# Group-normalised three-direction convolutional GRU scan with combining projection and residual

A Trainium2 kernel in raw Bass, and a series of changes to it. Each change is traced through the code, then its result is given.

The kernel group-normalises eight images, scans them with a convolutional GRU in three directions, and adds a combining projection to the input. Weights, inputs and states are scaled and split into fp16 `HI` and `LO` parts; TensorE multiplies the parts into PSUM banks, while ScalarE and VectorE do the gates, the blends and the splits. The gpsimd queue computes the `LO` parts of the first four weight units, and the sync queue loads the inputs and stores the chunks. An `opening` starts the three directions; `blocks` then runs the unrolled steps, a `Fori` loop and the last two steps. Each queue is written by hand, and counted semaphores such as `w_lo_done`, `x_hi_done`, `h_done` and `y_summed` order the engines.

## The inputs

The reference program's inputs, by name, type and shape:

~~~text
x: float32 [8, 128, 32, 32]
L0_conv_wih_d: float32 [384, 128]
L0_conv_whh_d: float32 [384, 128]
L0_conv_cw_d: float32 [128, 128, 3]
L0_conv_cb_d: float32 [128]
L0_conv_wih_u: float32 [384, 128]
L0_conv_whh_u: float32 [384, 128]
L0_conv_cw_u: float32 [128, 128, 3]
L0_conv_cb_u: float32 [128]
L0_conv_wih_l: float32 [384, 128]
L0_conv_whh_l: float32 [384, 128]
L0_conv_cw_l: float32 [128, 128, 3]
L0_conv_cb_l: float32 [128]
L0_conv_wih_r: float32 [384, 128]
L0_conv_whh_r: float32 [384, 128]
L0_conv_cw_r: float32 [128, 128, 3]
L0_conv_cb_r: float32 [128]
L0_conv_w_comb: float32 [128, 512]
L0_conv_b_comb: float32 [128]
~~~

## The kernel

This version passes the check below. Parts that the changes do not touch are left out, as marked.

~~~python
import concourse.bass as bass
import concourse.mybir as mybir
B, C, H, W = 8, 128, 32, 32
GROUPS = 32
GROUP_C = C // GROUPS
LINE = W
STEPS = H
COLS = B * LINE
PAD = LINE + 2
SPACE = H * W
DIRS = 3
GATES = 3
TAPS = 3
DIR_BLOCKS = 2 * GATES + TAPS
BLOCKS = DIRS + DIRS * DIR_BLOCKS
SETS = 2 * DIRS + 1
EPS = 1e-5
ACT_SCALE = 512.0
W_TOP = 2.0 ** 14
LEAST_SUM = 2.0 ** -100
HI, LO = 0, 1
COMB = DIRS
OUT_COLS = 512
STAT_ROWS = OUT_COLS // W
STATS_B = SPACE // OUT_COLS
CHUNK_ROWS = OUT_COLS // (B * W)
CHUNKS = H // CHUNK_ROWS
STORE_CHUNKS = 2
CONV_BANK = (0, 1, 1)
STORE_ROWS = STORE_CHUNKS * CHUNK_ROWS
RING = 6
COMB_SET = SETS - 1
ACT_IMAGES = (1, 4)
STRIP_COLS = 8
FRAME, STRIP, SECOND, CORE = range(4)
SET_GROUPS = ((0, 4), (4, SETS))
UNROLLED = 15
FRONT_WARM, CHAIN_WARM, TURN_WARM, LAST_WARM = 12, 4, 2, 7
class Cells:
    def __init__(self, rows, cols):
        self.rows, self.cols = slice(*rows), slice(*cols)
    def meets(self, rows, cols):
        return (self.rows.start < rows.stop and rows.start < self.rows.stop
                and self.cols.start < cols.stop and cols.start < self.cols.stop)
def ring_pieces(i):
    lo, end, width = 2 * i, H - 2 * i, W - 2 * i
    columns = [Cells((lo, end), (col, col + 1)) for col in (width - 1, width - 2)]
    rows = [Cells((row, row + 1), (0, width - 2)) for row in (lo, end - 1, lo + 1, end - 2)]
    return columns + rows
RINGS = H // 4
FIRST_ROWS = [Cells((row, row + 1), (0, W)) for row in (0, H - 1, 1, H - 2)]
FIRST_COLS = [Cells((2, H - 2), (col, col + 1)) for col in (W - 1, W - 2)]
SECOND_RING = ring_pieces(1)
AHEAD_PIECES = FIRST_ROWS + FIRST_COLS + SECOND_RING[0:3]
# ... lines 55 to 60 left out
SPLIT_IN_BLOCK = pieces_of_blocks()
PIECES = AHEAD_PIECES + [cells for block in sorted(SPLIT_IN_BLOCK) for cells in SPLIT_IN_BLOCK[block]]
def pieces_until(rows, cols):
    return max(n + 1 for n, cells in enumerate(PIECES) if cells.meets(rows, cols))
POOL_UNITS = ("in 0", "rec 0", "conv 0", "in 1")
DVE_UNITS = ("conv 1", "rec 1", "in 2", "conv 2", "rec 2", "comb")
UNITS = POOL_UNITS + DVE_UNITS
COMB_BLOCK = UNROLLED - 1, 2
SECOND_ON_ACT = {(1, 2): (6,), (2, 0): (7,), (2, 1): (4,), (2, 2): (5,)}
SECOND_ON_DVE = {(1, 1): (0,), (1, 2): (1,), (2, 0): (2,), (2, 1): (3,)}
CORE_ON_ACT = {(3,0): (0,), (3,1): (1,), (3,2):(2,), (4,0): (3,), (4,1):(4,), (4,2):(5,), (5,1):(6,), (5,2):(7,)}
CORE_ON_DVE = {}
def images_of(table):
    return tuple(b for block in sorted(table) for b in table[block])
NORMED_ON_DVE = ((0, 1, 2, 3, 4), (0, 1, 2, 3, 4, 5), images_of(SECOND_ON_DVE), images_of(CORE_ON_DVE))
NORMED_ON_ACT = ((5, 6, 7), (6, 7), images_of(SECOND_ON_ACT), images_of(CORE_ON_ACT))
def part_of(cells):
    if cells.rows.stop <= 4 or cells.rows.start >= H - 4:
        return FRAME
    if cells.cols.start >= W - STRIP_COLS:
        return STRIP
    return SECOND if cells.rows.stop <= 8 or cells.rows.start >= H - 8 else CORE
def normed_until(part, tables):
    return sum(len(table) for table in tables[0:part + 1])
def build(nc, x_d, w_d, bias_d, out_d):
    from contextlib import ExitStack
    f32, f16, i32 = mybir.dt.float32, mybir.dt.float16, mybir.dt.int32
    ALU, ACT = mybir.AluOpType, mybir.ActivationFunctionType
    with ExitStack() as ctx:
        def sb(name, shape, dt):
            return ctx.enter_context(nc.sbuf_tensor(name, shape, dt))
        def sem(name):
            return ctx.enter_context(nc.semaphore(name))
        def per_dir(name):
            return [sem(f"{name}_{k}") for k in range(DIRS)]
# ... lines 96 to 139 left out
        def bank(name):
            return ctx.enter_context(nc.psum_tensor(name, [C, 512], f32))
        rz_bank = [bank(f"rz_bank_{k}") for k in range(DIRS)]
        n_bank = [bank(f"n_bank_{k}") for k in range(DIRS)]
        conv_bank = [bank(f"conv_bank_{i}") for i in range(2)]
        y_bank = [rz_bank[0], n_bank[0], rz_bank[1], n_bank[1], conv_bank[0], conv_bank[1]]
        peak_bank = [conv_bank[0], n_bank[2]]
        avg_bank, var_bank = conv_bank[1], rz_bank[0]
        w_loaded = [sem(f"w_loaded_{k}") for k in range(DIRS + 1)]
        bias_loaded = sem("bias_loaded")
        x_loaded = [sem(f"x_loaded_{b}") for b in range(B)]
        pool_built = sem("pool_built")
        sides_zero = sem("sides_zero")
        stats_done = sem("stats_done")
        aggr_done = sem("aggr_done")
        act_stats = sem("act_stats")
        act_moments = sem("act_moments")
        mean_avg = sem("mean_avg")
        dve_chain = sem("dve_chain")
        top_done = sem("top_done")
        inverse_done = sem("inverse_done")
        descale_done = sem("descale_done")
        spread_done = sem("spread_done")
        var_avg = sem("var_avg")
        var_eps = sem("var_eps")
        pow_done = sem("pow_done")
        x_factor = sem("x_factor")
        x_normed = sem("x_normed")
        x_normed_act = sem("x_normed_act")
        x_hi_done = sem("x_hi_done")
        x_lo_done = sem("x_lo_done")
        x_col_done = sem("x_col_done")
        sum_done = sem("sum_done")
        sums_turned = sem("sums_turned")
        peak_done = sem("peak_done")
        peak_spread = sem("peak_spread")
        scale_done = sem("scale_done")
        w_hi_done = sem("w_hi_done")
        w_scaled = sem("w_scaled")
# ... lines 179 to 198 left out
        def line(k, step):
            return step if k == 0 else step * -1 + (STEPS - 1)
        def lagged(t, j, lag):
            return (j - lag) % DIRS, t + (j - lag) // DIRS
        def exists(step, last=STEPS - 1):
            return not isinstance(step, int) or 0 <= step <= last
        def is_first(step):
            return isinstance(step, int) and step == 0
        def blocks(eng, block, start):
            for t in range(1, UNROLLED):
                for j in range(DIRS):
                    if (t, j) >= start:
                        block(t, j)
            with eng.Fori(UNROLLED, STEPS - 1) as t:
                for j in range(DIRS):
                    block(t, j)
            for t in (STEPS - 1, STEPS):
                for j in range(DIRS):
                    block(t, j)
        def ahead(eng, *operands):
            for x in operands:
                if isinstance(x, int):
                    continue
                if isinstance(x, bass.AP):
                    eng.lower_ap(x)
                else:
                    eng.compute_val(x)
        def context_lines(k, s, part):
            return ctx_store[:, k, line(k, s), part, :, :].rearrange("p l b -> p (l b)")
        def w_block(part, k, n):
            return w_parts[:, part, DIRS + k * DIR_BLOCKS + n, :]
        def gate_scale(k):
            return descale[:, 2 * k:2 * k + 1]
        def residual(c):
            return x32[:, :, c * CHUNK_ROWS:(c + 1) * CHUNK_ROWS, :].rearrange("p b h w -> p b (h w)")
        def conv_scale(k):
            return descale[:, 2 * k + 1:2 * k + 2]
        def edges(ap):
            return ap.rearrange("p (g r) w -> p g (r w)", r=4)[:, 0:H // 4:H // 4 - 1, :]
        def strip(ap):
            return ap[:, 4:H - 4, W - STRIP_COLS:W]
        def second(ap):
            return ap.rearrange("p (g r) w -> p g r w", r=4)[:, 1:H // 4 - 1:H // 4 - 3, :, 0:W - STRIP_COLS]
        def core(ap):
            return ap[:, 8:H - 8, 0:W - STRIP_COLS]
        def piece(ap, part, cells):
            if cells.rows.stop - cells.rows.start == 1:
                line_of = ap[:, part, cells.rows.start, cells.cols, :]
            else:
                line_of = ap[:, part, cells.rows, cells.cols.start, :]
            return line_of.rearrange("p l (e o) -> p e l o", o=2)
        def piece_in(ap, cells):
            if cells.rows.stop - cells.rows.start == 1:
                return ap[:, :, cells.rows.start, cells.cols, :]
            return ap[:, :, cells.rows, cells.cols.start, :]
        def unit_blocks(unit):
            kind, *k = UNITS[unit].split()
            if kind == "comb":
# ... lines 257 to 260 left out
        def merged(ap):
            return ap.rearrange("p n c -> p (n c)")
        block = ctx.enter_context(nc.Block())
        @block.sync
        def _(sp):
            def load_weights(k):
                lo, hi = (DIRS + k * DIR_BLOCKS, DIRS + (k + 1) * DIR_BLOCKS) if k != COMB else (0, DIRS)
                sp.dma_start(w32[:, lo:hi, :], w_d[:, lo * C:hi * C].rearrange("p (n c) -> p n c", c=C)) \
                    .then_inc(w_loaded[k], 16)
            load_weights(0)
            load_weights(1)
            for b in range(B):
                sp.dma_start(x32[:, b, :, :], x_d[b, :, :, :]).then_inc(x_loaded[b], 16)
            for k in (2, COMB):
                load_weights(k)
            sp.dma_start(biases[:], bias_d).then_inc(bias_loaded, 16)
            whole = CHUNKS // STORE_CHUNKS - 1
            for n in range(whole):
                sp.wait_ge(y_summed, STORE_CHUNKS * (n + 1))
                sp.dma_start(out_d[:, :, n * STORE_ROWS:(n + 1) * STORE_ROWS, :]
                             .rearrange("b c h w -> c b (h w)"), y_sb[:, n, :, :]) \
                    .then_inc(y_stored, 16)
            for part in range(STORE_CHUNKS):
                c = STORE_CHUNKS * whole + part
                sp.wait_ge(y_summed, c + 1 + (CHUNK_ROWS - 1 if c == CHUNKS - 1 else 0))
                sp.dma_start(out_d[:, :, c * CHUNK_ROWS:(c + 1) * CHUNK_ROWS, :].rearrange("b c h w -> c b (h w)"),
                             y_sb[:, whole, :, part * CHUNK_ROWS * W:(part + 1) * CHUNK_ROWS * W]) \
                    .then_inc(y_stored, 16)
            sp.wait_ge(y_stored, 16 * (whole + STORE_CHUNKS))
        @block.gpsimd
        def _(pool):
            nc.gpsimd.memset(minus_half[:], -0.5)
            nc.gpsimd.memset(group_avg[:], 1.0 / GROUP_C).then_inc(pool_built, 1)
            groups = group_avg[:].rearrange("p (g c) -> p g c", g=GROUPS)
            pool.wait_ge(pool_built, 1)
            nc.gpsimd.affine_select(out=groups, in_=groups, compare_op=ALU.is_ge, fill=0.0, base=0,
                                    pattern=[[-GROUP_C, GROUPS], [0, GROUP_C]],
                                    channel_multiplier=1).then_inc(pool_built, 1)
            pool.wait_ge(pool_built, 2)
            nc.gpsimd.affine_select(out=groups, in_=groups, compare_op=ALU.is_ge, fill=0.0,
                                    base=GROUP_C - 1, pattern=[[GROUP_C, GROUPS], [0, GROUP_C]],
                                    channel_multiplier=-1).then_inc(pool_built, 1)
            nc.gpsimd.memset(ones[:], 1.0)
            nc.gpsimd.memset(unit_diag[:], 1.0).then_inc(pool_built, 1)
            pool.wait_ge(pool_built, 4)
            nc.gpsimd.affine_select(out=unit_diag[:], in_=unit_diag[:], compare_op=ALU.is_ge, fill=0.0, base=0,
                                    pattern=[[-1, C]], channel_multiplier=1).then_inc(pool_built, 1)
            pool.wait_ge(pool_built, 5)
            nc.gpsimd.affine_select(out=unit_diag[:], in_=unit_diag[:], compare_op=ALU.is_ge, fill=0.0, base=0,
                                    pattern=[[1, C]], channel_multiplier=-1).then_inc(pool_built, 1)
            for k in range(DIRS):
                nc.gpsimd.memset(context[k][:, 0:PAD:PAD - 1, :], 0.0).then_inc(sides_zero, 1)
            pool.wait_ge(scale_done, 1)
            for unit in range(len(POOL_UNITS)):
                n, lo, hi = unit_blocks(unit)
                nc.gpsimd.tensor_tensor(out=w_scaled32[:, unit, :], in0=merged(w32[:, lo:hi, :]),
                                        in1=w_scale[:, n:n + 1].to_broadcast([C, GATES * C]), op=ALU.mult) \
                    .then_inc(w_scaled, 1)
                pool.wait_ge(w_scaled, unit + 1)
                pool.wait_ge(w_hi_done, unit + 1)
                nc.gpsimd.tensor_tensor(out=merged(w_parts[:, LO, lo:hi, :]), in0=w_scaled32[:, unit, :],
                                        in1=merged(w_parts[:, HI, lo:hi, :]), op=ALU.subtract) \
                    .then_inc(w_lo_pool, 1)
            pool.wait_ge(var_eps, 1)
            nc.gpsimd.tensor_tensor(out=x_scale[:], in0=gvar[:], in1=minus_half[:], op=ALU.pow) \
                .then_inc(pow_done, 1)
        @block.scalar
        def _(act):
            act.wait_ge(pool_built, 1)
            nc.scalar.activation(first_sigmoid[:], minus_half[:, 0:1], ACT.Sigmoid)
            moments = [0]
            def moment(instruction):
                moments[0] += 1
                instruction.then_inc(act_moments, 1)
                act.wait_ge(act_moments, moments[0])
            def magnitude_sums(k):
                act.wait_ge(w_loaded[k], 16)
                for n, lo, hi in WEIGHT_SETS[2 * k:2 * k + 2]:
                    nc.scalar.activation(magnitudes[:, lo:hi, :], w32[:, lo:hi, :], ACT.Abs,
                                         accum_out=abs_sum[:, n:n + 1]).then_inc(sum_done, 1)
            def image_moments(b):
                i = ACT_IMAGES.index(b)
                act.wait_ge(x_loaded[b], 16)
                moment(nc.scalar.activation(summed[:, 2 * i, :, :], x32[:, b, :, :], ACT.Identity,
                                            accum_out=image_sum[:, i:i + 1]))
                moment(nc.scalar.activation(minus_mean[:, i:i + 1], image_sum[:, i:i + 1], ACT.Copy,
                                            scale=-1.0 / SPACE))
                nc.scalar.activation(meanvar[:, b, 0:1], minus_mean[:, i:i + 1], ACT.Copy, scale=-1.0) \
                    .then_inc(act_stats, 1)
                moment(nc.scalar.activation(summed[:, 2 * i + 1, :, :], x32[:, b, :, :], ACT.Square,
                                            bias=minus_mean[:, i:i + 1], accum_out=square_sum[:, i:i + 1]))
                nc.scalar.activation(meanvar[:, b, 1:2], square_sum[:, i:i + 1], ACT.Copy, scale=1.0 / SPACE) \
                    .then_inc(act_stats, 1)
            def weights_hi(unit):
                n, lo, hi = unit_blocks(unit)
                act.wait_ge(scale_done, 1 if n < SET_GROUPS[0][1] else 2)
                nc.scalar.activation(w_parts[:, HI, lo:hi, :], w32[:, lo:hi, :], ACT.Copy,
                                     scale=w_scale[:, n:n + 1]).then_inc(w_hi_done, 1)
            def normalise(b, cells):
                act.wait_ge(x_factor, 1)
                nc.scalar.activation(cells(x_norm[:, b // 2, :, :, b % 2]), cells(x32[:, b, :, :]), ACT.Identity,
                                     bias=x_shift[:, b:b + 1], scale=x_scale[:, b:b + 1]) \
                    .then_inc(x_normed_act, 1)
            def x_hi(cells):
                act.wait_ge(x_normed, normed_until(part_of(cells), NORMED_ON_DVE))
                act.wait_ge(x_normed_act, normed_until(part_of(cells), NORMED_ON_ACT))
                nc.scalar.activation(piece(x_rows, HI, cells), piece_in(x_norm, cells), ACT.Copy) \
                    .then_inc(x_hi_done, 1)
            magnitude_sums(0)
            magnitude_sums(1)
            image_moments(ACT_IMAGES[0])
            for unit in range(2):
                weights_hi(unit)
            image_moments(ACT_IMAGES[1])
            for unit in range(2, UNITS.index("in 2")):
                weights_hi(unit)
            for k in (2, COMB):
                magnitude_sums(k)
            for b in NORMED_ON_ACT[FRAME]:
                normalise(b, edges)
            for cells in FIRST_ROWS:
                x_hi(cells)
            act.wait_ge(bias_loaded, 16)
            act.wait_ge(sides_zero, DIRS)
            def gates(k, s):
                act.wait_ge(rz_ready[k], s + 1)
                if is_first(s):
                    nc.scalar.activation(rz[k][:, 1, :], rz_bank[k][:, COLS:2 * COLS],
# ... lines 389 to 392 left out
            def new_value(k, s):
                if is_first(s):
                    act.wait_ge(n_ready[k], 1)
                    nc.scalar.activation(nval[k][:], n_bank[k][:, 0:COLS], ACT.Tanh,
                                         scale=gate_scale(k)).then_inc(n_done[k], 1)
                else:
                    act.wait_ge(npre_done[k], s)
                    nc.scalar.activation(nval[k][:], npre[k][:], ACT.Tanh).then_inc(n_done[k], 1)
            def hidden(k, s):
                act.wait_ge(conv_ready[k], s + 1)
                nc.scalar.activation(hval[k][:], conv_bank[CONV_BANK[k]][:, 0:COLS], ACT.Tanh,
                                     bias=biases[:, k:k + 1], scale=conv_scale(k)).then_inc(h_done[k], 1)
            def context_hi(k, s):
                act.wait_ge(ctx_done[k], s + 1)
                nc.scalar.activation(context_lines(k, s, HI), context[k][:].rearrange("p l b -> p (l b)"),
                                     ACT.Copy, scale=ACT_SCALE).then_inc(ctx_hi_done[k], 1)
            def hidden_hi(k, s):
                act.wait_ge(h_done[k], s + 1)
                nc.scalar.activation(h_parts[k][:, HI, :], hval[k][:], ACT.Copy, scale=ACT_SCALE) \
                    .then_inc(h_hi_done[k], 1)
# ... lines 413 to 435 left out
            def opening():
                gates(0, 0)
                new_value(0, 0)
                gates(1, 0)
                new_value(1, 0)
                weights_hi(UNITS.index("in 2"))
                normalise(6, strip)
                normalise(7, strip)
                hidden(0, 0)
                hidden_hi(0, 0)
                x_hi(FIRST_COLS[0])
                weights_hi(UNITS.index("conv 2"))
                hidden(1, 0)
                hidden_hi(1, 0)
                gates(0, 1)
                x_hi(FIRST_COLS[1])
                gates(2, 0)
                new_value(2, 0)
                weights_hi(UNITS.index("rec 2"))
                new_value(0, 1)
                context_hi(2, 0)
                gates(1, 1)
                x_hi(SECOND_RING[0])
                context_hi(0, 1)
                x_hi(SECOND_RING[1])
                hidden(2, 0)
                hidden_hi(2, 0)
                x_hi(SECOND_RING[2])
            opening()
            blocks(act, steps, (1, 1))
            for c in range(CHUNKS):
                nc.scalar.activation(residual(c), residual(c), ACT.Identity,
                                     bias=biases[:, DIRS:DIRS + 1]).then_inc(x_biased, 1)
        @block.vector
        def _(dve):
            chained = [0]
            def chain(instruction):
                chained[0] += 1
                instruction.then_inc(dve_chain, 1)
                dve.wait_ge(dve_chain, chained[0])
            counted = [0]
            def image_stats(b):
                dve.wait_ge(x_loaded[b], 16)
                for i in range(STATS_B):
                    rows = slice(i * STAT_ROWS, (i + 1) * STAT_ROWS)
                    nc.vector.bn_stats(out=stats[:, b, i, :],
                                       in_=x32[:, b, rows, :].rearrange("p h w -> p (h w)")) \
                        .then_inc(stats_done, 1)
                counted[0] += STATS_B
                dve.wait_ge(stats_done, counted[0])
                nc.vector.bn_aggr(out=meanvar[:, b, :], in_=stats[:, b, :, :].rearrange("p i s -> p (i s)")) \
                    .then_inc(aggr_done, 1)
            def spread():
                dve.wait_ge(mean_avg, 1)
                chain(nc.vector.tensor_tensor(out=dev[:], in0=meanvar[:, :, 0], in1=avg_bank[:, 0:B],
                                              op=ALU.subtract))
                chain(nc.vector.tensor_tensor(out=dev[:], in0=dev[:], in1=dev[:], op=ALU.mult))
                nc.vector.tensor_tensor(out=dev[:], in0=dev[:], in1=meanvar[:, :, 1],
                                        op=ALU.add).then_inc(spread_done, 1)
                nc.vector.tensor_copy(gmean[:], avg_bank[:, 0:B])
            def variance():
                dve.wait_ge(var_avg, 1)
                nc.vector.tensor_scalar(gvar[:], var_bank[:, 0:B], EPS, ACT_SCALE ** -2, ALU.add,
                                        ALU.mult).then_inc(var_eps, 1)
            def shift():
                dve.wait_ge(pow_done, 1)
                nc.vector.scalar_tensor_tensor(x_shift[:], gmean[:], -1.0, x_scale[:],
                                               ALU.mult, ALU.mult).then_inc(x_factor, 1)
            def normalise(b, cells):
                nc.vector.tensor_scalar(cells(x_norm[:, b // 2, :, :, b % 2]), cells(x32[:, b, :, :]),
                                        gmean[:, b:b + 1], x_scale[:, b:b + 1],
                                        ALU.subtract, ALU.mult).then_inc(x_normed, 1)
            lo_count = [0]
            def x_lo(cells):
                lo_count[0] += 1
                dve.wait_ge(x_hi_done, lo_count[0])
                nc.vector.tensor_tensor(out=piece(x_rows, LO, cells), in0=piece_in(x_norm, cells),
                                        in1=piece(x_rows, HI, cells),
                                        op=ALU.subtract).then_inc(x_lo_done, 1)
            def weights_lo(unit):
                n, lo, hi = unit_blocks(unit)
                dve.wait_ge(w_hi_done, unit + 1)
                nc.vector.scalar_tensor_tensor(merged(w_parts[:, LO, lo:hi, :]), merged(w32[:, lo:hi, :]),
                                               w_scale[:, n:n + 1], merged(w_parts[:, HI, lo:hi, :]),
                                               ALU.mult, ALU.subtract).then_inc(w_lo_done, 1)
            def sets_peak(n):
                sets = SET_GROUPS[n][1] - SET_GROUPS[n][0]
                dve.wait_ge(sums_turned, n + 1)
                chain(nc.vector.tensor_reduce(peak[n][0:sets, :], peak_bank[n][0:sets, 0:C],
                                              mybir.AxisListType.X, ALU.max))
                nc.vector.tensor_scalar(peak_diag[n][0:sets, 0:sets], unit_diag[0:sets, 0:sets],
                                        peak[n][0:sets, :], LEAST_SUM, ALU.mult, ALU.max) \
                    .then_inc(peak_done, 1)
            def weight_scales(n):
                sets = slice(*SET_GROUPS[n])
                count = sets.stop - sets.start
                dve.wait_ge(peak_spread, n + 1)
                nc.vector.tensor_scalar(pow2[:, sets].bitcast(i32), peak_bank[n][:, C:C + count].bitcast(i32),
                                        0x7F800000, None, ALU.bitwise_and).then_inc(top_done, 1)
                if n == 1:
                    x_lo(FIRST_ROWS[1])
                dve.wait_ge(top_done, n + 1)
                nc.vector.reciprocal(w_scale[:, sets], pow2[:, sets]).then_inc(inverse_done, 1)
                nc.vector.tensor_scalar(descale[:, sets], pow2[:, sets], 1.0 / (W_TOP * ACT_SCALE), None,
                                        ALU.mult).then_inc(descale_done, 1)
                if n == 1:
                    x_lo(FIRST_ROWS[2])
                dve.wait_ge(inverse_done, n + 1)
                nc.vector.tensor_scalar(w_scale[:, sets], w_scale[:, sets], W_TOP, None, ALU.mult) \
                    .then_inc(scale_done, 1)
            image_stats(0)
            sets_peak(0)
            weight_scales(0)
            for b in (2, 3, 5, 6, 7):
                image_stats(b)
            spread()
            weights_lo(UNITS.index("conv 1"))
            variance()
            sets_peak(1)
            weights_lo(UNITS.index("rec 1"))
            shift()
            for b in NORMED_ON_DVE[FRAME]:
                normalise(b, edges)
# ... lines 559 to 563 left out
            normalise(NORMED_ON_DVE[STRIP][2], strip)
            def lines(ap):
                return ap.rearrange("p (l b) -> p l b", b=B)
            def blend(k, s):
                zh, z = rz[k][:, 0, :], rz[k][:, 1, :]
                dve.wait_ge(n_done[k], s + 1)
                if is_first(s):
                    dve.wait_ge(sig_done[k], 1)
                    nc.vector.scalar_tensor_tensor(context[k][:, 1:1 + LINE, :], lines(z), 1.0, lines(nval[k][:]),
                                                   ALU.subtract, ALU.mult, reverse0=True).then_inc(ctx_done[k], 1)
                else:
                    nc.vector.scalar_tensor_tensor(nval[k][:], z, 1.0, nval[k][:], ALU.subtract,
# ... lines 576 to 579 left out
            def reset_hidden(k, s):
                dve.wait_ge(sig_done[k], s + 1)
                dve.wait_ge(n_ready[k], s + 1)
                nc.vector.scalar_tensor_tensor(npre[k][:], n_bank[k][:, COLS:2 * COLS], gate_scale(k),
                                               rz[k][:, 0, :], ALU.mult, ALU.mult).then_inc(rh_done[k], 1)
            def context_hi(k, s):
                dve.wait_ge(ctx_done[k], s + 1)
                nc.vector.tensor_scalar(context_lines(k, s, HI), context[k][:].rearrange("p l b -> p (l b)"),
                                        ACT_SCALE, None, ALU.mult).then_inc(ctx_hi_done[k], 1)
            def context_lo(k, s):
                dve.wait_ge(ctx_hi_done[k], s + 1)
                nc.vector.scalar_tensor_tensor(
                    context_lines(k, s, LO), context[k][:].rearrange("p l b -> p (l b)"), ACT_SCALE,
                    context_lines(k, s, HI), ALU.mult, ALU.subtract).then_inc(ctx_lo_done[k], 1)
            def tanh_argument(k, s):
                dve.wait_ge(rh_done[k], s)
                nc.vector.scalar_tensor_tensor(npre[k][:], n_bank[k][:, 0:COLS], gate_scale(k),
                                               npre[k][:], ALU.mult, ALU.add).then_inc(npre_done[k], 1)
            def hidden_lo(k, s):
                dve.wait_ge(h_hi_done[k], s + 1)
                nc.vector.scalar_tensor_tensor(h_parts[k][:, LO, :], hval[k][:], ACT_SCALE,
                                               h_parts[k][:, HI, :], ALU.mult,
                                               ALU.subtract).then_inc(h_lo_done[k], 1)
            def z_times_h(k):
                nc.vector.tensor_tensor(out=rz[k][:, 0, :], in0=rz[k][:, 1, :], in1=hval[k][:], op=ALU.mult)
            def steps(t, j):
                now, nxt, before = lagged(t, j, 0), lagged(t, j, -1), lagged(t, j, 1)
                if exists(now[1]):
                    ahead(dve, now[1] + 1, context_lines(*now, HI), context_lines(*now, LO))
                    blend(*now)
                if isinstance(t, int):
                    for cells in SPLIT_IN_BLOCK.get((t, j), ()):
                        x_lo(cells)
                    for b in SECOND_ON_DVE.get((t, j), ()):
                        normalise(b, second)
                    for b in CORE_ON_DVE.get((t, j), ()):
                        normalise(b, core)
                    if (t, j) == COMB_BLOCK:
                        weights_lo(UNITS.index("comb"))
                if exists(nxt[1]):
                    reset_hidden(*nxt)
                if exists(now[1]):
                    context_lo(*now)
                if exists(nxt[1]):
# ... lines 624 to 628 left out
            def opening():
                blend(0, 0)
                context_hi(0, 0)
                blend(1, 0)
                context_lo(0, 0)
                context_hi(1, 0)
                context_lo(1, 0)
                normalise(3, strip)
                normalise(4, strip)
                normalise(5, strip)
                hidden_lo(0, 0)
                weights_lo(UNITS.index("in 2"))
                x_lo(FIRST_COLS[0])
                hidden_lo(1, 0)
                weights_lo(UNITS.index("conv 2"))
                reset_hidden(0, 1)
                tanh_argument(0, 1)
                x_lo(FIRST_COLS[1])
                blend(2, 0)
                z_times_h(0)
                blend(0, 1)
                context_lo(2, 0)
                weights_lo(UNITS.index("rec 2"))
                reset_hidden(1, 1)
                context_lo(0, 1)
                tanh_argument(1, 1)
                x_lo(SECOND_RING[0])
                x_lo(SECOND_RING[1])
                hidden_lo(2, 0)
                z_times_h(1)
                x_lo(SECOND_RING[2])
            dve.wait_ge(sides_zero, DIRS)
            opening()
            blocks(dve, steps, (1, 1))
            def sum_rows(c, first, end):
                start = c % STORE_CHUNKS * CHUNK_ROWS
                nc.vector.scalar_tensor_tensor(
                    y_sb[:, c // STORE_CHUNKS, :, (start + first) * W:(start + end) * W],
                    y_bank[(c + first) % RING][:, 0:(end - first) * W * B].rearrange("p (s b) -> p b s", b=B),
                    descale[:, COMB_SET:COMB_SET + 1],
                    x32[:, :, c * CHUNK_ROWS + first:c * CHUNK_ROWS + end, :].rearrange("p b h w -> p b (h w)"),
                    ALU.mult, ALU.add).then_inc(y_summed, 1)
            for c in range(CHUNKS - 1):
                dve.wait_ge(y_ready, c + 1)
                dve.wait_ge(x_biased, c + 1)
                sum_rows(c, 0, CHUNK_ROWS)
            dve.wait_ge(x_biased, CHUNKS)
            for row in range(CHUNK_ROWS):
                dve.wait_ge(y_ready, CHUNKS + row)
                sum_rows(CHUNKS - 1, row, row + 1)
        @block.tensor
        def _(pe):
            def lines(ap):
                return ap.rearrange("p (l b) -> p l b", b=B)
            def turn_sums(n):
                first, end = SET_GROUPS[n]
                pe.wait_ge(sum_done, end)
                nc.tensor.matmul(peak_bank[n][0:end - first, 0:C], abs_sum[:, first:end], unit_diag[:],
                                 start=True, stop=True).then_inc(sums_turned, 1)
            def spread_peaks(n):
                first, end = SET_GROUPS[n]
                pe.wait_ge(peak_done, n + 1)
                nc.tensor.matmul(peak_bank[n][:, C:C + end - first], ones[0:end - first, :],
                                 peak_diag[n][0:end - first, 0:end - first], start=True, stop=True) \
                    .then_inc(peak_spread, 1)
            def warm(products):
                for _ in range(products):
                    nc.tensor.matmul(rz_bank[2][:], w_block(HI, 0, 0),
                                     merged(w_parts[:, HI, DIRS:DIRS + OUT_COLS // C, :]),
                                     start=True, stop=True, skip_group_check=True)
# ... lines 699 to 702 left out
            warm(FRONT_WARM)
            pe.wait_ge(aggr_done, B - len(ACT_IMAGES))
            pe.wait_ge(act_stats, 2 * len(ACT_IMAGES))
            nc.tensor.matmul(avg_bank[:, 0:B], group_avg[:], meanvar[:, :, 0],
                             start=True, stop=True).then_inc(mean_avg, 1)
            warm(CHAIN_WARM)
            pe.wait_ge(spread_done, 1)
            nc.tensor.matmul(var_bank[:, 0:B], group_avg[:], dev[:],
                             start=True, stop=True).then_inc(var_avg, 1)
            turn_sums(1)
            warm(TURN_WARM)
            spread_peaks(1)
            warm(CHAIN_WARM)
            pe.wait_ge(x_factor, 1)
            warm(LAST_WARM)
            def passes(out, k, n, parts, hi_or_lo, start=False, stop=False):
                last = nc.tensor.matmul(out, w_block(HI, k, n), parts(hi_or_lo), start=start,
                                        stop=stop and hi_or_lo == LO, skip_group_check=True)
                if hi_or_lo == HI:
                    last = nc.tensor.matmul(out, w_block(LO, k, n), parts(HI), start=False, stop=False,
                                            skip_group_check=True)
                return last
            def unit_ready(unit):
                if unit in POOL_UNITS:
                    pe.wait_ge(w_lo_pool, POOL_UNITS.index(unit) + 1)
                else:
                    pe.wait_ge(w_lo_done, DVE_UNITS.index(unit) + 1)
            def input_products(k, s):
                first = is_first(s)
                def x_parts(part):
                    if k == 2:
                        return x_rows[:, part, :, line(k, s), :]
                    return x_rows[:, part, line(k, s), :, :]
# ... lines 736 to 741 left out
                    if first:
                        unit_ready(f"in {k}")
                        pe.wait_ge(x_hi_done, needed)
                    else:
                        pe.wait_ge(x_lo_done, needed)
                ahead(pe, s, x_parts(HI), x_parts(LO))
                if not first:
                    pe.wait_ge(sig_done[k], s)
                halves = [lines(rz_bank[k][:, gate * COLS:(gate + 1) * COLS]) for gate in range(2)]
                if first:
                    passes(halves[1], k, 1, x_parts, HI, start=True)
                    pe.wait_ge(x_lo_done, needed)
                    passes(halves[1], k, 1, x_parts, LO, stop=True).then_inc(rz_ready[k], 1)
                else:
                    for gate in range(2):
                        passes(halves[gate], k, gate, x_parts, HI, start=gate == 0)
                        passes(halves[gate], k, gate, x_parts, LO)
                if isinstance(s, int) and s == 1:
                    pe.wait_ge(n_done[k], 1)
                elif not first:
                    pe.wait_ge(npre_done[k], s - 1)
                passes(lines(n_bank[k][:, 0:COLS]), k, 2, x_parts, HI, start=True)
                last = passes(lines(n_bank[k][:, 0:COLS]), k, 2, x_parts, LO, stop=first)
                if first:
                    last.then_inc(n_ready[k], 1)
            def hidden_products(k, s):
                def parts(part):
                    return h_parts[k][:, part, :]
                pe.wait_ge(h_hi_done[k], s)
                for gate in range(2):
                    passes(rz_bank[k][:, gate * COLS:(gate + 1) * COLS], k, GATES + gate, parts, HI)
                pe.wait_ge(h_lo_done[k], s)
                for gate in range(2):
                    last = passes(rz_bank[k][:, gate * COLS:(gate + 1) * COLS], k, GATES + gate, parts, LO,
                                  stop=gate == 1)
                last.then_inc(rz_ready[k], 1)
                passes(n_bank[k][:, COLS:2 * COLS], k, GATES + 2, parts, HI)
                passes(n_bank[k][:, COLS:2 * COLS], k, GATES + 2, parts, LO, stop=True) \
                    .then_inc(n_ready[k], 1)
            def convolution(k, s):
                out = lines(conv_bank[CONV_BANK[k]][:, 0:COLS])
                def tap_lines(part, tap):
                    return ctx_store[:, k, line(k, s), part, tap:tap + LINE, :]
                ahead(pe, s + 1, *(tap_lines(part, tap) for part in (HI, LO) for tap in range(TAPS)))
                pe.wait_ge(ctx_hi_done[k], s + 1)
                if k == 2:
                    pe.wait_ge(h_done[1], s + 1)
                elif not is_first(s):
                    pe.wait_ge(h_done[2 if k == 1 else 0], s)
                for part in (HI, LO):
                    if part == LO:
                        pe.wait_ge(ctx_lo_done[k], s + 1)
                    for tap in range(TAPS):
                        last = passes(out, k, 2 * GATES + tap,
                                      lambda p: tap_lines(p, tap), part,
                                      start=part == HI and tap == 0, stop=tap == TAPS - 1)
                last.then_inc(conv_ready[k], 1)
            def chunk_part(c, k, first=0, end=CHUNK_ROWS):
                rows = slice(c * CHUNK_ROWS + first, c * CHUNK_ROWS + end)
                out = y_bank[(c + first) % RING][:, 0:(end - first) * W * B] \
                    .rearrange("p (h w b) -> p h w b", h=end - first, b=B)
                def ctx_part(p):
                    if k == 2:
                        cells = slice(1 + rows.start, 1 + rows.stop)
                        return ctx_store[:, 2, :, p, cells, :].rearrange("p w h b -> p h w b")
                    return ctx_store[:, k, rows, p, 1:1 + LINE, :]
# ... lines 808 to 831 left out
            def opening():
                input_products(0, 0)
                input_products(1, 0)
                input_products(0, 1)
                unit_ready("conv 0")
                convolution(0, 0)
                unit_ready("conv 1")
                convolution(1, 0)
                unit_ready("rec 0")
                input_products(1, 1)
                hidden_products(0, 1)
                input_products(2, 0)
                unit_ready("rec 1")
                hidden_products(1, 1)
                input_products(2, 1)
                unit_ready("conv 2")
                convolution(2, 0)
# ... lines 849 to 881 left out
WEIGHT_SETS = _weight_sets()
def kernel(**inputs):
# ... lines 884 to 900 left out
    aps = [nc.dram_tensor(f"{n}_dram", a.shape, mybir.dt.from_np(a.dtype), kind="ExternalInput").ap()
           for n, a in arrays.items()]
    out = nc.dram_tensor("out_dram", (B, C, H, W), mybir.dt.float32, kind="ExternalOutput").ap()
# ... lines 904 to 906 left out
~~~

## The check

Each version is built for the chip and then run in the instruction-level simulator with its race detector on. The run must end, and the outputs must be finite and agree with the reference within bounds. A version can fail by a data race (a PSUM bank conflict among them), a semaphore race, a deadlock, NaN or inf, wrong values, a read of memory that it has not written, or a refusal by the build. The simulator fills memory that was never written with NaN and refuses most reads of bytes that still belong to an earlier tile.

## Change 1, to the kernel above

~~~diff
--- before.py
+++ after.py
@@ -30,7 +30,7 @@
 STORE_ROWS = STORE_CHUNKS * CHUNK_ROWS
 RING = 6
 COMB_SET = SETS - 1
-ACT_IMAGES = (1, 4)
+ACT_IMAGES = (1, 5)
 STRIP_COLS = 8
 FRAME, STRIP, SECOND, CORE = range(4)
 SET_GROUPS = ((0, 4), (4, SETS))
@@ -269,8 +269,11 @@
                     .then_inc(w_loaded[k], 16)
             load_weights(0)
             load_weights(1)
-            for b in range(B):
+            for b in range(B - 1):
                 sp.dma_start(x32[:, b, :, :], x_d[b, :, :, :]).then_inc(x_loaded[b], 16)
+            for i in range(STATS_B):
+                rows = slice(i * STAT_ROWS, (i + 1) * STAT_ROWS)
+                sp.dma_start(x32[:, B - 1, rows, :], x_d[B - 1, :, rows, :]).then_inc(x_loaded[B - 1], 16)
             for k in (2, COMB):
                 load_weights(k)
             sp.dma_start(biases[:], bias_d).then_inc(bias_loaded, 16)
@@ -369,10 +372,10 @@
             magnitude_sums(0)
             magnitude_sums(1)
             image_moments(ACT_IMAGES[0])
-            for unit in range(2):
+            for unit in range(4):
                 weights_hi(unit)
             image_moments(ACT_IMAGES[1])
-            for unit in range(2, UNITS.index("in 2")):
+            for unit in range(4, UNITS.index("in 2")):
                 weights_hi(unit)
             for k in (2, COMB):
                 magnitude_sums(k)
@@ -475,8 +478,8 @@
                 dve.wait_ge(dve_chain, chained[0])
             counted = [0]
             def image_stats(b):
-                dve.wait_ge(x_loaded[b], 16)
                 for i in range(STATS_B):
+                    dve.wait_ge(x_loaded[b], 16 * (i + 1) if b == B - 1 else 16)
                     rows = slice(i * STAT_ROWS, (i + 1) * STAT_ROWS)
                     nc.vector.bn_stats(out=stats[:, b, i, :],
                                        in_=x32[:, b, rows, :].rearrange("p h w -> p (h w)")) \
@@ -546,7 +549,7 @@
             image_stats(0)
             sets_peak(0)
             weight_scales(0)
-            for b in (2, 3, 5, 6, 7):
+            for b in (2, 3, 4, 6, 7):
                 image_stats(b)
             spread()
             weights_lo(UNITS.index("conv 1"))
~~~

The change loads the last image in two halves that both count on `x_loaded[B - 1]`, gives `ScalarE` the moments of image 5 instead of 4, and runs `weights_hi` for four units before them. Two things are to be checked: whether `x_loaded[B - 1]` at 16 means the first half of `x32` has landed, and whether every image's `meanvar` is written exactly once before `mean_avg`.

`STATS_B` is 2 and `STAT_ROWS` is 16, so the sync queue issues two transfers for image 7, rows 0:16 and rows 16:32, back to back. Each adds 16 to `x_loaded[B - 1]`, and the sync queue waits for nothing between them. The Trainium skill's page "DMA: Bandwidth & Descriptors" says that a transfer's 16 is made of single increments from engines that finish independently. A tile of 128 partitions uses all 16. One engine can post for both halves while another has posted for neither, and the sum is still 16.

In `image_stats(7)` the vector queue waits for 16 at `i` = 0 and then reads `x32[:, 7, 0:16, :]`. Either transfer's increments can complete that value, so it does not stand for the first half. Only 32 stands for both. The wait is a semaphore race, and on a chip `bn_stats` could read rows that have not landed.

The `meanvar` columns hold: `ScalarE` writes images 1 and 5, `VectorE` writes 0, 2, 3, 4, 6 and 7. `aggr_done` reaches 6 and `act_stats` reaches 4, as awaited.

Verdict: it fails with a semaphore race.

Result: the version failed with a semaphore race.

~~~text
SemaphoreRace: DVE (I-943) waits for semaphore $112 x_loaded_7 >= 16, which can be met by SP (I-61) (incremented it to 16) and also by SP (I-62) (incremented it to 32): on hardware the wait may pass after either.
~~~

## Change 2, to the kernel above

~~~diff
--- before.py
+++ after.py
@@ -30,7 +30,8 @@
 STORE_ROWS = STORE_CHUNKS * CHUNK_ROWS
 RING = 6
 COMB_SET = SETS - 1
-ACT_IMAGES = (1, 4)
+ACT_IMAGES = (1, 5)
+HALVED_IMAGES = (6, 7)
 STRIP_COLS = 8
 FRAME, STRIP, SECOND, CORE = range(4)
 SET_GROUPS = ((0, 4), (4, SETS))
@@ -147,7 +148,7 @@
         avg_bank, var_bank = conv_bank[1], rz_bank[0]
         w_loaded = [sem(f"w_loaded_{k}") for k in range(DIRS + 1)]
         bias_loaded = sem("bias_loaded")
-        x_loaded = [sem(f"x_loaded_{b}") for b in range(B)]
+        x_loaded = [[sem(f"x_loaded_{b}_{i}") for i in range(STATS_B if b in HALVED_IMAGES else 1)] for b in range(B)]
         pool_built = sem("pool_built")
         sides_zero = sem("sides_zero")
         stats_done = sem("stats_done")
@@ -270,7 +271,9 @@
             load_weights(0)
             load_weights(1)
             for b in range(B):
-                sp.dma_start(x32[:, b, :, :], x_d[b, :, :, :]).then_inc(x_loaded[b], 16)
+                for i, loaded in enumerate(x_loaded[b]):
+                    rows = slice(i * H // len(x_loaded[b]), (i + 1) * H // len(x_loaded[b]))
+                    sp.dma_start(x32[:, b, rows, :], x_d[b, :, rows, :]).then_inc(loaded, 16)
             for k in (2, COMB):
                 load_weights(k)
             sp.dma_start(biases[:], bias_d).then_inc(bias_loaded, 16)
@@ -340,7 +343,7 @@
                                          accum_out=abs_sum[:, n:n + 1]).then_inc(sum_done, 1)
             def image_moments(b):
                 i = ACT_IMAGES.index(b)
-                act.wait_ge(x_loaded[b], 16)
+                act.wait_ge(x_loaded[b][0], 16)
                 moment(nc.scalar.activation(summed[:, 2 * i, :, :], x32[:, b, :, :], ACT.Identity,
                                             accum_out=image_sum[:, i:i + 1]))
                 moment(nc.scalar.activation(minus_mean[:, i:i + 1], image_sum[:, i:i + 1], ACT.Copy,
@@ -369,10 +372,10 @@
             magnitude_sums(0)
             magnitude_sums(1)
             image_moments(ACT_IMAGES[0])
-            for unit in range(2):
+            for unit in range(4):
                 weights_hi(unit)
             image_moments(ACT_IMAGES[1])
-            for unit in range(2, UNITS.index("in 2")):
+            for unit in range(4, UNITS.index("in 2")):
                 weights_hi(unit)
             for k in (2, COMB):
                 magnitude_sums(k)
@@ -475,8 +478,9 @@
                 dve.wait_ge(dve_chain, chained[0])
             counted = [0]
             def image_stats(b):
-                dve.wait_ge(x_loaded[b], 16)
                 for i in range(STATS_B):
+                    if i < len(x_loaded[b]):
+                        dve.wait_ge(x_loaded[b][i], 16)
                     rows = slice(i * STAT_ROWS, (i + 1) * STAT_ROWS)
                     nc.vector.bn_stats(out=stats[:, b, i, :],
                                        in_=x32[:, b, rows, :].rearrange("p h w -> p (h w)")) \
@@ -546,7 +550,7 @@
             image_stats(0)
             sets_peak(0)
             weight_scales(0)
-            for b in (2, 3, 5, 6, 7):
+            for b in (2, 3, 4, 6, 7):
                 image_stats(b)
             spread()
             weights_lo(UNITS.index("conv 1"))
@@ -709,10 +713,10 @@
             pe.wait_ge(spread_done, 1)
             nc.tensor.matmul(var_bank[:, 0:B], group_avg[:], dev[:],
                              start=True, stop=True).then_inc(var_avg, 1)
+            warm(CHAIN_WARM)
             turn_sums(1)
-            warm(TURN_WARM)
+            warm(CHAIN_WARM)
             spread_peaks(1)
-            warm(CHAIN_WARM)
             pe.wait_ge(x_factor, 1)
             warm(LAST_WARM)
             def passes(out, k, n, parts, hi_or_lo, start=False, stop=False):
@@ -748,17 +752,19 @@
                 if not first:
                     pe.wait_ge(sig_done[k], s)
                 halves = [lines(rz_bank[k][:, gate * COLS:(gate + 1) * COLS]) for gate in range(2)]
+                for gate in range(2):
+                    passes(halves[gate], k, gate, x_parts, HI, start=gate == 0)
+                    if not first:
+                        passes(halves[gate], k, gate, x_parts, LO)
                 if first:
-                    passes(halves[1], k, 1, x_parts, HI, start=True)
                     pe.wait_ge(x_lo_done, needed)
-                    passes(halves[1], k, 1, x_parts, LO, stop=True).then_inc(rz_ready[k], 1)
+                    for gate in range(2):
+                        last = passes(halves[gate], k, gate, x_parts, LO, stop=gate == 1)
+                if first:
+                    last.then_inc(rz_ready[k], 1)
+                elif isinstance(s, int) and s == 1:
+                    pe.wait_ge(n_done[k], 1)
                 else:
-                    for gate in range(2):
-                        passes(halves[gate], k, gate, x_parts, HI, start=gate == 0)
-                        passes(halves[gate], k, gate, x_parts, LO)
-                if isinstance(s, int) and s == 1:
-                    pe.wait_ge(n_done[k], 1)
-                elif not first:
                     pe.wait_ge(npre_done[k], s - 1)
                 passes(lines(n_bank[k][:, 0:COLS]), k, 2, x_parts, HI, start=True)
                 last = passes(lines(n_bank[k][:, 0:COLS]), k, 2, x_parts, LO, stop=first)
@@ -779,15 +785,15 @@
                 passes(n_bank[k][:, COLS:2 * COLS], k, GATES + 2, parts, LO, stop=True) \
                     .then_inc(n_ready[k], 1)
             def convolution(k, s):
-                out = lines(conv_bank[CONV_BANK[k]][:, 0:COLS])
+                out = lines(conv_bank[k % 2][:, 0:COLS])
                 def tap_lines(part, tap):
                     return ctx_store[:, k, line(k, s), part, tap:tap + LINE, :]
                 ahead(pe, s + 1, *(tap_lines(part, tap) for part in (HI, LO) for tap in range(TAPS)))
                 pe.wait_ge(ctx_hi_done[k], s + 1)
                 if k == 2:
-                    pe.wait_ge(h_done[1], s + 1)
+                    pe.wait_ge(h_done[0], s + 1)
                 elif not is_first(s):
-                    pe.wait_ge(h_done[2 if k == 1 else 0], s)
+                    pe.wait_ge(h_done[1 if k == 1 else 2], s)
                 for part in (HI, LO):
                     if part == LO:
                         pe.wait_ge(ctx_lo_done[k], s + 1)
~~~

The change loads images 6 and 7 in halves with own semaphores, reassigns image moments, and reorders warm-up products, first-step gate products and `convolution` banks. Two things are to be checked: whether each `bn_stats` waits for the `x_loaded` semaphore covering the rows it reads, and whether `hidden` reads, for every direction, the bank that `convolution` fills under the `h_done` waits.

Images 6 and 7 have two semaphores each, and the load cuts their rows at `i * H // 2`, giving 0:16 and 16:32; `STAT_ROWS` is 16. `image_stats` waits for `x_loaded[b][i]` before `bn_stats` number `i`. The other images have one entry for all 32 rows, awaited at `i` = 0 on the same queue. `image_moments` takes entry 0 of images 1 and 5, which load whole. Every statistic reads landed rows.

`convolution` now fills `conv_bank[k % 2]`, which is banks 0, 1, 0. Its waits fit that layout: direction 2 waits on `h_done[0]`, direction 0 on `h_done[2]`, direction 1 on `h_done[1]`. `hidden`, however, reads `conv_bank[CONV_BANK[k]]`, and `CONV_BANK = (0, 1, 1)`. In the opening, `convolution(1, 0)` fills bank 1, then `convolution(2, 0)` fills bank 0 and raises `conv_ready[2]`. `hidden(2, 0)` passes that wait and reads bank 1.

`hval[2]` is therefore the tanh of direction 1's sums under direction 2's scale and bias. Bank 1 has been written, so the numbers are finite, but direction 2 carries a wrong hidden state into the output.

Verdict: it gives wrong values.

Result: the version gave wrong values.

~~~text
output 0 (8, 128, 32, 32): relative error 2.142e-01 (under 2e-2 is asked for); farthest at (3, 25, 15, 26): 0.07483264803886414 for -1.1646754741668701
~~~

## Change 3, to the kernel above

~~~diff
--- before.py
+++ after.py
@@ -67,12 +67,12 @@
 UNITS = POOL_UNITS + DVE_UNITS
 COMB_BLOCK = UNROLLED - 1, 2
 SECOND_ON_ACT = {(1, 2): (6,), (2, 0): (7,), (2, 1): (4,), (2, 2): (5,)}
-SECOND_ON_DVE = {(1, 1): (0,), (1, 2): (1,), (2, 0): (2,), (2, 1): (3,)}
+SECOND_ON_POOL = (0, 1, 2, 3)
 CORE_ON_ACT = {(3,0): (0,), (3,1): (1,), (3,2):(2,), (4,0): (3,), (4,1):(4,), (4,2):(5,), (5,1):(6,), (5,2):(7,)}
 CORE_ON_DVE = {}
 def images_of(table):
     return tuple(b for block in sorted(table) for b in table[block])
-NORMED_ON_DVE = ((0, 1, 2, 3, 4), (0, 1, 2, 3, 4, 5), images_of(SECOND_ON_DVE), images_of(CORE_ON_DVE))
+NORMED_ON_DVE = ((0, 1, 2, 3, 4), (0, 1, 2, 3, 4, 5), (), images_of(CORE_ON_DVE))
 NORMED_ON_ACT = ((5, 6, 7), (6, 7), images_of(SECOND_ON_ACT), images_of(CORE_ON_ACT))
 def part_of(cells):
     if cells.rows.stop <= 4 or cells.rows.start >= H - 4:
@@ -166,6 +166,7 @@
         x_factor = sem("x_factor")
         x_normed = sem("x_normed")
         x_normed_act = sem("x_normed_act")
+        x_normed_pool = sem("x_normed_pool")
         x_hi_done = sem("x_hi_done")
         x_lo_done = sem("x_lo_done")
         x_col_done = sem("x_col_done")
@@ -324,6 +325,12 @@
             pool.wait_ge(var_eps, 1)
             nc.gpsimd.tensor_tensor(out=x_scale[:], in0=gvar[:], in1=minus_half[:], op=ALU.pow) \
                 .then_inc(pow_done, 1)
+            pool.wait_ge(x_factor, 1)
+            for n, b in enumerate(SECOND_ON_POOL):
+                pool.wait_ge(h_hi_done[n % 2], 1 + n // 2)
+                nc.gpsimd.tensor_scalar(second(x_norm[:, b // 2, :, :, b % 2]), second(x32[:, b, :, :]),
+                                        gmean[:, b:b + 1], x_scale[:, b:b + 1],
+                                        ALU.subtract, ALU.mult).then_inc(x_normed_pool, 1)
         @block.scalar
         def _(act):
             act.wait_ge(pool_built, 1)
@@ -364,6 +371,8 @@
             def x_hi(cells):
                 act.wait_ge(x_normed, normed_until(part_of(cells), NORMED_ON_DVE))
                 act.wait_ge(x_normed_act, normed_until(part_of(cells), NORMED_ON_ACT))
+                if part_of(cells) >= SECOND:
+                    act.wait_ge(x_normed_pool, len(SECOND_ON_POOL))
                 nc.scalar.activation(piece(x_rows, HI, cells), piece_in(x_norm, cells), ACT.Copy) \
                     .then_inc(x_hi_done, 1)
             magnitude_sums(0)
@@ -610,8 +619,6 @@
                 if isinstance(t, int):
                     for cells in SPLIT_IN_BLOCK.get((t, j), ()):
                         x_lo(cells)
-                    for b in SECOND_ON_DVE.get((t, j), ()):
-                        normalise(b, second)
                     for b in CORE_ON_DVE.get((t, j), ()):
                         normalise(b, core)
                     if (t, j) == COMB_BLOCK:
@@ -657,25 +664,18 @@
                 hidden_lo(2, 0)
                 z_times_h(1)
                 x_lo(SECOND_RING[2])
+                weights_lo(UNITS.index("rec 2"))
             dve.wait_ge(sides_zero, DIRS)
             opening()
             blocks(dve, steps, (1, 1))
-            def sum_rows(c, first, end):
-                start = c % STORE_CHUNKS * CHUNK_ROWS
-                nc.vector.scalar_tensor_tensor(
-                    y_sb[:, c // STORE_CHUNKS, :, (start + first) * W:(start + end) * W],
-                    y_bank[(c + first) % RING][:, 0:(end - first) * W * B].rearrange("p (s b) -> p b s", b=B),
-                    descale[:, COMB_SET:COMB_SET + 1],
-                    x32[:, :, c * CHUNK_ROWS + first:c * CHUNK_ROWS + end, :].rearrange("p b h w -> p b (h w)"),
-                    ALU.mult, ALU.add).then_inc(y_summed, 1)
-            for c in range(CHUNKS - 1):
+            for c in range(CHUNKS):
                 dve.wait_ge(y_ready, c + 1)
                 dve.wait_ge(x_biased, c + 1)
-                sum_rows(c, 0, CHUNK_ROWS)
-            dve.wait_ge(x_biased, CHUNKS)
-            for row in range(CHUNK_ROWS):
-                dve.wait_ge(y_ready, CHUNKS + row)
-                sum_rows(CHUNKS - 1, row, row + 1)
+                part = c % STORE_CHUNKS
+                nc.vector.scalar_tensor_tensor(
+                    y_sb[:, c // STORE_CHUNKS, :, part * CHUNK_ROWS * W:(part + 1) * CHUNK_ROWS * W],
+                    y_bank[c % RING][:].rearrange("p (s b) -> p b s", b=B),
+                    descale[:, COMB_SET:COMB_SET + 1], residual(c), ALU.mult, ALU.add).then_inc(y_summed, 1)
         @block.tensor
         def _(pe):
             def lines(ap):
@@ -709,10 +709,10 @@
             pe.wait_ge(spread_done, 1)
             nc.tensor.matmul(var_bank[:, 0:B], group_avg[:], dev[:],
                              start=True, stop=True).then_inc(var_avg, 1)
+            warm(CHAIN_WARM)
             turn_sums(1)
-            warm(TURN_WARM)
+            warm(CHAIN_WARM)
             spread_peaks(1)
-            warm(CHAIN_WARM)
             pe.wait_ge(x_factor, 1)
             warm(LAST_WARM)
             def passes(out, k, n, parts, hi_or_lo, start=False, stop=False):
~~~

The change moves four `second` normalisations to the gpsimd queue, adds a `weights_lo` call for `rec 2`, sums the last chunk whole and reorders warm-up products. Two things are to be checked: whether each count of `w_lo_done` still stands for the unit that `unit_ready` names, and whether the `y_summed` and `y_ready` counts and `y_bank` indices agree across engines for the last chunk.

The vector queue now calls `weights_lo` for conv 1, rec 1, in 2, conv 2, rec 2, rec 2 again and comb. `unit_ready` asks for 5 for rec 2, which the first rec 2 store gives, and for 6 for comb, which the second rec 2 store now gives instead of comb.

That second call waits only for `w_hi_done` ≥ 9, which the first call had already awaited, and rewrites the `LO` blocks of rec 2 in `w_parts`. `hidden_products(2, 1)` reads those blocks as `w_block(LO, 2, GATES + gate)` once `h_hi_done[2]` is 1. `hidden_lo(2, 0)` on the vector queue is released by that same count. After it come `z_times_h(1)`, which waits for nothing, and `x_lo(SECOND_RING[2])`, which waits for `ScalarE`. Read and rewrite are unordered, a data race on `w_parts`. Both stores evaluate one expression, so here it is the detector's ordering rule that breaks.

A second fault sits in the tail: `y_summed` ends at 16, while the sync queue awaits 17 for chunk 15. The vector opening runs earlier, so the race is met first.

Verdict: it fails with a data race.

Result: the version failed with a data race.

~~~text
RaceCondition: Single-core race (core 0)
WRITE(w_parts) without proper synchronization with prior op READ(w_parts) which is PE instruction #138, but this WRITE is only synchronized with PE instructions through #127.
Prior Instruction I-2106 :  PE Matmult out=[dt.float32@rz_bank_2_set:[[512, 128], [1, 256]]] in=[dt.float16@h_parts_2_set:[[512, 128], [1, 256]], dt.float16@w_parts_set+6912:[[7680, 128], [1, 128]]] start_tensor_calc=False stop_tensor_calc=False tile_size=(128, 128) tile_position=(0, 0) 
[cut]
~~~

## Change 4, to the kernel above

~~~diff
--- before.py
+++ after.py
@@ -30,7 +30,8 @@
 STORE_ROWS = STORE_CHUNKS * CHUNK_ROWS
 RING = 6
 COMB_SET = SETS - 1
-ACT_IMAGES = (1, 4)
+ACT_IMAGES = (1, 5)
+HALVED_IMAGES = (6, 7)
 STRIP_COLS = 8
 FRAME, STRIP, SECOND, CORE = range(4)
 SET_GROUPS = ((0, 4), (4, SETS))
@@ -147,7 +148,7 @@
         avg_bank, var_bank = conv_bank[1], rz_bank[0]
         w_loaded = [sem(f"w_loaded_{k}") for k in range(DIRS + 1)]
         bias_loaded = sem("bias_loaded")
-        x_loaded = [sem(f"x_loaded_{b}") for b in range(B)]
+        x_loaded = [[sem(f"x_loaded_{b}_{i}") for i in range(STATS_B if b in HALVED_IMAGES else 1)] for b in range(B)]
         pool_built = sem("pool_built")
         sides_zero = sem("sides_zero")
         stats_done = sem("stats_done")
@@ -270,7 +271,9 @@
             load_weights(0)
             load_weights(1)
             for b in range(B):
-                sp.dma_start(x32[:, b, :, :], x_d[b, :, :, :]).then_inc(x_loaded[b], 16)
+                for i, loaded in enumerate(x_loaded[b]):
+                    rows = slice(i * H // len(x_loaded[b]), (i + 1) * H // len(x_loaded[b]))
+                    sp.dma_start(x32[:, b, rows, :], x_d[b, :, rows, :]).then_inc(loaded, 16)
             for k in (2, COMB):
                 load_weights(k)
             sp.dma_start(biases[:], bias_d).then_inc(bias_loaded, 16)
@@ -340,7 +343,7 @@
                                          accum_out=abs_sum[:, n:n + 1]).then_inc(sum_done, 1)
             def image_moments(b):
                 i = ACT_IMAGES.index(b)
-                act.wait_ge(x_loaded[b], 16)
+                act.wait_ge(x_loaded[b][0], 16)
                 moment(nc.scalar.activation(summed[:, 2 * i, :, :], x32[:, b, :, :], ACT.Identity,
                                             accum_out=image_sum[:, i:i + 1]))
                 moment(nc.scalar.activation(minus_mean[:, i:i + 1], image_sum[:, i:i + 1], ACT.Copy,
@@ -369,10 +372,10 @@
             magnitude_sums(0)
             magnitude_sums(1)
             image_moments(ACT_IMAGES[0])
-            for unit in range(2):
+            for unit in range(4):
                 weights_hi(unit)
             image_moments(ACT_IMAGES[1])
-            for unit in range(2, UNITS.index("in 2")):
+            for unit in range(4, UNITS.index("in 2")):
                 weights_hi(unit)
             for k in (2, COMB):
                 magnitude_sums(k)
@@ -475,8 +478,9 @@
                 dve.wait_ge(dve_chain, chained[0])
             counted = [0]
             def image_stats(b):
-                dve.wait_ge(x_loaded[b], 16)
                 for i in range(STATS_B):
+                    if i < len(x_loaded[b]):
+                        dve.wait_ge(x_loaded[b][i], 16)
                     rows = slice(i * STAT_ROWS, (i + 1) * STAT_ROWS)
                     nc.vector.bn_stats(out=stats[:, b, i, :],
                                        in_=x32[:, b, rows, :].rearrange("p h w -> p (h w)")) \
@@ -546,7 +550,7 @@
             image_stats(0)
             sets_peak(0)
             weight_scales(0)
-            for b in (2, 3, 5, 6, 7):
+            for b in (2, 3, 4, 6, 7):
                 image_stats(b)
             spread()
             weights_lo(UNITS.index("conv 1"))
~~~

The change loads images 6 and 7 in halves with a semaphore each, gives `image_moments` image 5 instead of 4, and runs `weights_hi` for four units before it. Two things are to be checked: whether each `bn_stats` waits on the `x_loaded` entry covering its rows, and whether those four `weights_hi` calls wait on nothing that needs the later `act_stats` counts.

Images 6 and 7 load as rows 0:16 and 16:32, since `i * H // 2` steps by 16, and `STAT_ROWS` is 16. `bn_stats` number `i` waits for `x_loaded[b][i]` at 16, and each entry receives exactly one transfer. The Trainium skill's page "DMA: Bandwidth & Descriptors" says that the full 16 means all data landed. Images 0, 2, 3 and 4 have one entry for 32 rows, awaited before either `bn_stats`. Each read covers landed rows.

Units 0 to 3 belong to directions 0 and 1, whose scales are columns `2 * k` and `2 * k + 1`, all below `SET_GROUPS[0][1]` = 4. So each `weights_hi` waits for `scale_done` ≥ 1. In the kernel above, units 0 and 1 await that same value ahead of the second `image_moments`. It comes from `weight_scales(0)`, issued after `image_stats(0)` and `sets_peak(0)`, with the sums of `magnitude_sums(0)` and `magnitude_sums(1)` earlier on `ScalarE`. These calls need no later `act_stats` count.

Images 1 and 5 then bring `act_stats` to 4; images 0, 2, 3, 4, 6 and 7 bring `aggr_done` to 6. Those are the values awaited before `mean_avg`.

Verdict: it passes the check.

Result: the version passed the check.
